# A change to a kernel

A Trainium2 kernel in raw Bass. Each change is traced through the code before it is run; then its result is given, and at the end why.

## The inputs

The reference program's inputs, by name, type and shape:

~~~text
x: float32 [32, 64, 512]
ctx_1024: float32 [32, 1601, 512]
L0_xattn_w_sim: float32 [1536]
L0_xattn_b_sim: float32 [1]
L0_xattn_W_qv: float32 [2048, 512]
L0_xattn_b_qv: float32 [512]
L0_attn_decay: float32 [512]
L0_attn_Wr: float32 [512, 512]
L0_attn_br: float32 [512]
L0_attn_Wg: float32 [512, 512]
L0_attn_bg: float32 [512]
L0_attn_Wo: float32 [512, 512]
L0_attn_bo: float32 [512]
L0_attn_ln_w: float32 [512]
L0_attn_ln_b: float32 [512]
L0_ffn_gate_w: float32 [8, 512]
L0_ffn_gate_up_proj: float32 [8, 512, 1024]
L0_ffn_down_proj: float32 [8, 512, 512]
~~~

## The kernel

This version passes the check below. Parts that the changes do not touch are left out, as marked.

~~~python
from contextlib import ExitStack
import concourse.bass as bass
from concourse import mybir
F32 = mybir.dt.float32
F32R = mybir.dt.float32r
BF16 = mybir.dt.bfloat16
I32 = mybir.dt.int32
U32 = mybir.dt.uint32
ALU = mybir.AluOpType
ACT = mybir.ActivationFunctionType
AX = mybir.AxisListType
P = 128
# ... lines 13 to 15 left out
        self.B, self.L, self.D = x.shape
# ... lines 17 to 19 left out
        self.C = self.D // P
        self.PAIRS = self.N // P
# ... lines 22 to 35 left out
Q = 32
# ... lines 37 to 48 left out
def turn(bank, name, p, step):
    if step == "first":
        return FIRST_TURNS[bank].index(name)
    order = LAST_TURNS if step == "last" else FULL_TURNS
    return len(FIRST_TURNS[bank]) + p * len(FULL_TURNS[bank]) + order[bank].index(name)
def before(p):
# ... lines 55 to 61 stand in the diff
    sems = []
    with ExitStack() as stack:
        def sb(name, shape, dt=F32):
            return stack.enter_context(nc.sbuf_tensor(name, shape, dt))
        def sem(name):
            sems.append(nc.alloc_semaphore(name=name))
            return sems[-1]
        ctx_two = [[x2[:, b * TWO:(b + 1) * TWO, :] for b in range(2)], [sb(f"ctx_two{b}", [P, TWO, D]) for b in range(2)]]
        ctx_one = [sb(f"ctx_one{b}", [P, ONE, D]) for b in range(2)]
        qr = x2[:, 2 * TWO:2 * TWO + C, :].rearrange("p c (e i) -> p (c e) i", e=QUADS)
# ... lines 72 to 76 left out
        xb = [sb(f"xb{s}", [P, D]) for s in range(2)]
# ... lines 78 to 112 left out
        T = [stack.enter_context(nc.psum_tensor(f"T{s}", [P, 512], F32)) for s in range(2)]
        O = stack.enter_context(nc.psum_tensor("O", [P, 512], F32))
        Y = stack.enter_context(nc.psum_tensor("Y", [P, 512], F32))
# ... lines 116 to 121 left out
        ctx_one_in = [sem(f"ctx_one_in{i}") for i in range(len(PARTS_ONE))]
# ... lines 123 to 129 stand in the diff
        rstd_ready, nr_ready = sem("rstd_ready"), sem("nr_ready")
# ... lines 131 to 154 left out
        x1_ready = sem("x1_ready")
        def first(p):
            return isinstance(p, int) and p == 0
# ... lines 158 to 176 left out
        def _(sp):
# ... lines 178 to 192 left out
            with nc.allow_non_contiguous_dma(reason="two small weight vectors, a column for each block of 32"):
                for a in range(QUADS):
                    rows = slice(a * Q, (a + 1) * Q)
# ... lines 196 to 211 left out
            def step(p, s, load, store):
                nxt = p + 1 if isinstance(p, int) else sp.snap(p + 1)
                if load:
                    after = p + 2 if isinstance(p, int) else sp.snap(p + 2)
                if store:
                    prev = p - 1 if isinstance(p, int) else sp.snap(p - 1)
                    sp.wait_ge(x1_ready, p)
                    sp.dma_start(x1[prev], xb[1 - s][:]).then_inc(x1_out, 16)
                for i in range(len(PARTS_ONE)):
                    sp.wait_ge(av_one, len(PARTS_ONE) * p + i + 1)
                    load_part(i, nxt)
                if load:
                    sp.wait_ge(av_done, p + 1)
                    load_two(s, after)
                    sp.wait_ge(hc_ready, p + 2)
                    sp.wait_ge(xb_ready, p + 2)
                    load_x(after)
            step(0, 0, True, False)
            with sp.Fori(0, (PAIRS - 4) // 2) as i:
                step(2 * i + 1, 1, True, True)
                step(2 * i + 2, 0, True, True)
            step(PAIRS - 3, 1, True, True)
            step(PAIRS - 2, 0, False, True)
            sp.wait_ge(av_done, PAIRS - 1)
            sp.wait_ge(x1_out, 16 * (PAIRS - 2))
            ahead.load(sp)
# ... lines 238 to 245 stand in the diff
                pool.memset(ctx_one[b][64:96, ONE - 1, :], 0.0).then_inc(tail_zero, 1)
# ... lines 247 to 263 left out
            def body(p, s, step, loads):
                f = p + 1
                if step == "full":
                    if first(p):
                        pool.wait_ge(wqv_in, 32)
                    own_weights(p, 0)
                    own_weights(p, 1)
                if step != "last":
                    if later(f, 2):
                        pool.wait_ge(x1_out, 16 * (f - 1))
                    pool.wait_ge(x_in, 16 * (f + 1))
                    pool.tensor_tensor(xb[1 - s if step != "first" else 0][:], x_sb[:], bqv_b[:], ALU.add).then_inc(xb_ready, 1)
                if step == "full":
                    own_weights(p, 2)
                    own_weights(p, 3)
                if loads is not None:
                    power(f + 1)
# ... lines 281 to 284 left out
        def _(pe):
# ... lines 286 to 292 left out
            def turn_probs(q, p, step):
# ... lines 294 to 297 left out
                for i in range(n):
                    pos = AV_ORDER[n0 + i]
                    rows = tile_rows(pos)
# ... lines 301 to 308 left out
            def spread_queries(f, fs):
                pe.wait_ge(hcT_ready, f + 1)
                for e in range(QUADS):
                    rows = slice(e * Q, (e + 1) * Q)
# ... lines 313 to 333 left out
            def values(p, s, step):
                pe.wait_ge(hqh_ready, p)
                for n, pos in enumerate(AV_ORDER):
# ... lines 337 to 345 left out
                    for b in range(2):
                        rows = tile_rows(pos)
                        src, i = context(s, b, pos)
# ... lines 349 to 406 left out
        def _(act):
            copy = nc.scalar.copy
# ... lines 409 to 421 left out
            def queries(f, e):
                act.wait_ge(q_full, QUADS * f + e + 1)
                for c in range(C):
                    k = c * QUADS + e
                    act.activation(qr[:, k, :], S[:, e, c * P:(c + 1) * P], ACT.Identity,
                                   scale=w3R[:, k:k + 1], bias=w2R[:, k:k + 1]).then_inc(q_ready, 1)
            def body(p, s, step, loads):
# ... lines 429 to 464 left out
                if front:
# ... lines 466 to 470 left out
                    def exp(i, a0, a1, pos, n, w):
                        act.activation(probs4[:, a0:a1, pos:pos + n, 0:w], S4[:, a0:a1, pos:pos + n, 0:w], ACT.Exp, bias=nmx[:, 0:1],
                                       accum_out=z4[:, i:i + 1]).then_inc(exp_done, 1)
# ... lines 474 to 478 left out
                    drain_probs(act, copy, 1, p, step)
                    drain_probs(act, copy, 2, p, step)
                    drain_probs(act, copy, 3, p, step)
                if loads is not None:
                    tokens(f + 1, s if back else 1)
            for e in range(QUADS):
                rows = slice(e * Q, (e + 1) * Q)
                act.copy(spread[rows, :].rearrange("p (a s) -> p a s", a=QUADS),
                         ident[rows, None, rows].to_broadcast([Q, QUADS, Q])).then_inc(spread_ready, 1)
# ... lines 488 to 491 left out
        def _(dve):
            copy = nc.vector.tensor_copy
            dve.wait_ge(const_in, 176)
            def norm_stats(f):
# ... lines 496 to 500 left out
                dve.bn_aggr(mv[:], stats[:]).then_inc(stat_done, 1)
# ... lines 502 to 510 stand in the diff
                if loads is not None:
                    dve.wait_ge(ctx_two_in[fs], 32 * loads)
# ... lines 513 to 534 left out
            def body(p, s, step, loads):
                front, back = step != "last", step != "first"
                f, fs = p + 1, (1 - s) if back else 0
                if front:
                    dve.wait_ge(hc_ready, f + 1)
                    dve.wait_ge(tcol_ready, f)
                    dve.tensor_tensor_reduce(out=f3[:].rearrange("p c i -> p (c i)"), in0=tok_rows[:], in1=w1_b[:], scale=1.0, scalar=0.0,
                                             op0=ALU.mult, op1=ALU.add, accum_out=s1[:]).then_inc(s1_ready, 1)
# ... lines 543 to 592 left out
                if front:
# ... lines 594 to 596 left out
                    if loads is not None:
                        turn_ahead(f + 1, s if back else 1, loads, (0,))
                    drain_probs(dve, copy, 0, p, step)
# ... lines 600 to 603 left out
                    dve.reciprocal(rz[:], zsum[:]).then_inc(rz_ready, 1)
# ... lines 605 to 611 stand in the diff
                dve.tensor_tensor(f3[:], hcT[s][:], T[0][:].rearrange("p (c i) -> p c i", c=C),
# ... lines 613 to 618 left out
def make_identity(nc, ident):
    with nc.semaphore("ident_zero") as ident_zero, nc.Block() as block:
        @block.gpsimd
        def _(pool):
            pool.memset(ident[:], 0.0).then_inc(ident_zero, 1)
# ... lines 624 to 626 left out
class RecurrenceWeights:
    def __init__(self, nc, sh, Wr, Wo, decay, ln_w, ln_b, bo, gate_w, stack):
        def sb(name, shape):
            return stack.enter_context(nc.sbuf_tensor(name, shape, F32))
        self.Wr, self.Wo = (sb(n, [P, sh.C, sh.D]) for n in ("wr_rows", "wo_rows"))
        self.ln_w, self.ln_b, self.bo = (sb(n, [P, sh.D]) for n in ("lnw_b", "lnb_b", "bo_b"))
        self.gate_w = sb("gw", [sh.E, sh.D])
        self.decay = sb("dec_h", [P, P])
        self.transfers = [(rows[:], src.rearrange("(k p) d -> p k d", p=P)) for rows, src in ((self.Wr, Wr), (self.Wo, Wo))]
        self.transfers += [(rows[:], bcast_row(src)) for rows, src in ((self.ln_w, ln_w), (self.ln_b, ln_b), (self.bo, bo))]
        self.transfers += [(self.gate_w[:], gate_w)]
        self.transfers += [(self.decay[c * sh.B:(c + 1) * sh.B, :],
# ... lines 639 to 652 stand in the diff
class GatesAhead:
    def __init__(self, nc, sh, x1, Wg, x2, stack):
        self.tiles = 8
        self.wg_rows = x2[:, self.tiles:self.tiles + sh.C, :]
        self.x_in, self.w_in = (stack.enter_context(nc.semaphore(n)) for n in ("gates_x_in", "gates_w_in"))
        self.transfers = [(self.wg_rows, Wg.rearrange("(k p) d -> p k d", p=P), self.w_in),
                          (x2[:, 0:self.tiles, :], x1[0:self.tiles].rearrange("k p d -> p k d"), self.x_in)]
# ... lines 660 to 666 stand in the diff
        def sb(name, shape, dt=F32):
            return stack.enter_context(nc.sbuf_tensor(name, shape, dt))
        def sem(name):
            return stack.enter_context(nc.semaphore(name))
        wg_rows = ahead.wg_rows
# ... lines 672 to 676 left out
        xt = rt.x2
# ... lines 678 to 683 left out
        u, cc = rw.u, rw.c
# ... lines 685 to 687 left out
        mhalf = sb("g_mhalf", [P, 1])
# ... lines 689 to 694 stand in the diff
        uc_out = rw.uc_out
# ... lines 696 to 704 left out
        xnH_ready, xnL_ready = sem("g_xnH_ready"), sem("g_xnL_ready")
        z_full = sem("g_z_full")
        zt_ready = sem("g_zt_ready")
        z_ready = sem("g_z_ready")
# ... lines 709 to 715 stand in the diff
        @block.sync
        def _(sp):
# ... lines 718 to 724 stand in the diff
            def store(k, s):
                base = bass.ds(k * P, P) if isinstance(k, int) else bass.ds(sp.snap(k * P), P)
# ... lines 727 to 729 left out
                sp.dma_start(c_rows[base], cc[s][:].rearrange("p (c e) -> p c e", c=C)).then_inc(uc_out[s], 16)
# ... lines 731 to 736 stand in the diff
            pool.wait_ge(half_set, 1)
# ... lines 738 to 756 left out
            def step(k, m, stored):
                if not (isinstance(k, int) and k + 2 >= TILES):
                    power(k + 2, m % 2)
                if not (isinstance(k, int) and k + 1 >= TILES):
                    less_br(k + 1, (m + 1) % 4)
                if later(k, 2):
                    c_product(k - 2, (m - 2) % 4, stored)
# ... lines 764 to 777 left out
        def _(pe):
            pe.wait_ge(ahead.w_in, 16)
# ... lines 780 to 784 left out
            def turn(k, s):
                pe.wait_ge(xn_ready, k + 1)
                if later(k, 2):
                    pe.wait_ge(xnL_ready, k - 1)
                for c in range(C):
                    last = pe.transpose(T[s][:, c * P:(c + 1) * P], xn[s][:, c * P:(c + 1) * P], ident[:])
                last.then_inc(xT_full, 1)
            def gates(k, s):
                pe.wait_ge(xnL_ready, k + 1)
                if later(k, 2):
                    pe.wait_ge(zt_ready, k - 1)
                for c in range(C):
                    pe.matmul(Z[s][:], xnH[s][:, c, :], wgH[:, c, :], start=(c == 0), stop=False)
                    pe.matmul(Z[s][:], xnH[s][:, c, :], wgL[:, c, :], start=False, stop=False)
                    last = pe.matmul(Z[s][:], xnL[s][:, c, :], wgH[:, c, :], start=False, stop=(c == C - 1))
                last.then_inc(z_full, 1)
# ... lines 801 to 820 stand in the diff
                act.wait_ge(wT_full, k + 1)
                act.copy(wgH[:, :, k * P:(k + 1) * P], WT[k][:].rearrange("p (c e) -> p c e", c=C)).then_inc(wH_ready, 1)
            def norm(k, s):
                tile = xt[:, k if isinstance(k, int) else act.snap(k), :]
                act.wait_ge(ahead.x_in, 16)
# ... lines 826 to 829 left out
                act.activation(xn[s][:], tile, ACT.Identity, scale=rstd[s][:, 0:1], bias=nr[s][:, 0:1]).then_inc(xn_ready, 1)
            def drain(k, s):
# ... lines 832 to 834 left out
                act.copy(xnH[s][:], T[s][:].rearrange("p (c i) -> p c i", c=C)).then_inc(xnH_ready, 1)
# ... lines 836 to 840 left out
            def step(k, s):
                if not (isinstance(k, int) and k + 1 >= TILES):
                    drain(k + 1, 1 - s)
                if later(k, 1):
                    gate(k - 1, 1 - s)
                if not (isinstance(k, int) and k + 2 >= TILES):
                    norm(k + 2, s)
# ... lines 848 to 850 left out
            act.wait_ge(row_in, 48)
            act.activation(om_b[:], dec_b[:], ACT.Sigmoid).then_inc(om_done, 1)
            for k in range(4):
                step(k, k % 2)
# ... lines 855 to 866 stand in the diff
                dve.wait_ge(om_done, 1)
                dve.tensor_scalar(om_b[:], om_b[:], -1.0, 1.0, ALU.mult, ALU.add).then_inc(om_done, 1)
                dve.wait_ge(om_done, 2)
            def statistics(k, s):
                tile = xt[:, k if isinstance(k, int) else dve.snap(k), :]
                dve.wait_ge(ahead.x_in, 16)
                if later(k, MID):
                    dve.wait_ge(x_mid, 16)
                    dve.wait_ge(x_end, 16)
# ... lines 876 to 890 left out
            def low_x(k, s):
# ... lines 892 to 894 left out
                dve.tensor_tensor(xnL[s][:], T[s][:].rearrange("p (c i) -> p c i", c=C), xnH[s][:].bitcast(F32),
                                  ALU.subtract).then_inc(xnL_ready, 1)
# ... lines 897 to 901 left out
            def u_product(k, s, stored):
                dve.wait_ge(z_ready, k + 1)
                if later(k, 2):
# ... lines 905 to 921 stand in the diff
                    statistics(k + 3, 1 - s)
                gate(k, s)
# ... lines 924 to 932 left out
            with dve.Fori(2, TILES // 2 - 2) as i:
                step(2 * i, 0, i - 1)
                step(2 * i + 1, 1, i - 1)
            for k in range(TILES - 4, TILES):
# ... lines 937 to 944 stand in the diff
        self.tiles = (2 * sh.N + sh.E * (P - 1)) // P
        self.spare = self.tiles - 2 * sh.N // P
        self.rows = sh.E * self.region + self.spare * P
        tiles, E = sh.N // P, sh.E
        def sb(name, shape, dt=F32):
            return stack.enter_context(nc.sbuf_tensor(name, shape, dt))
        self.x2 = x2
# ... lines 952 to 961 left out
def recurrence(nc, sh, ident, x1, u_d, c_d, rw, rt, ex):
    D, C, E, B = sh.D, sh.C, sh.E, sh.B
    TILES, ST = sh.N // P, P // B
# ... lines 965 to 967 left out
    with ExitStack() as stack:
        def sb(name, shape, dt=F32):
            return stack.enter_context(nc.sbuf_tensor(name, shape, dt))
        def sem(name):
            return stack.enter_context(nc.semaphore(name))
# ... lines 973 to 981 stand in the diff
        df_h = sb("df_h", [P, P])
# ... lines 983 to 987 left out
        ut = [sb(f"ut{s}", [P, ST, P]) for s in range(2)]
        ct = [sb(f"ct{s}", [P, ST, P]) for s in range(2)]
# ... lines 990 to 1005 left out
        ahead, equal = sb("ahead", [P, E, E]), sb("equal", [P, E, E])
# ... lines 1007 to 1018 left out
        more = sb("more", [P, E, TILES])
# ... lines 1020 to 1030 left out
        Wb = [psum(f"Wb{s}") for s in range(2)]
        zero_set, zero_out = sem("zero_set"), sem("zero_out")
# ... lines 1033 to 1041 stand in the diff
        wo_done, xp_ready, x2_ready = sem("wo_done"), sem("xp_ready"), sem("x2_ready")
        st3_done, ln3_ready, rs3_ready = sem("st3_done"), sem("ln3_ready"), sem("rs3_ready")
# ... lines 1044 to 1048 left out
        block = stack.enter_context(nc.Block())
        x1_tiles = x1.rearrange("k p d -> (k p) d").rearrange("(b k t) d -> k t b d", t=ST, k=TILES)
        def first(k):
            return isinstance(k, int) and k == 0
        def k1(k):
            return isinstance(k, int) and k == 1
        def has(j):
            return not isinstance(j, int) or 0 <= j < TILES
        def walk(eng, body):
            for k in range(TILES):
# ... lines 1059 to 1078 stand in the diff
            AHEAD = TILES - 2
            first_unwritten = sh.N // P
            unwritten = [range(first_unwritten + i, rt.tiles, AHEAD) for i in range(AHEAD)]
# ... lines 1082 to 1108 stand in the diff
            pool.memset(mhalf[:], -0.5).then_inc(consts, 1)
# ... lines 1110 to 1147 left out
            def add_bo(j, s, half, loads):
                cols = slice(half * D // 2, (half + 1) * D // 2)
                if half == 0:
                    pool.wait_ge(x_in[s], 16 * loads)
                if first(j):
                    pool.wait_ge(bo_ready, 1)
                pool.tensor_tensor(xt[s][:, cols], xt[s][:, cols], bo_b[:, cols], ALU.add).then_inc(xp_ready, 1)
            def body(k, n, scan, loads):
# ... lines 1156 to 1168 left out
                for st in range(ST):
                    if not (st == 0 and first(k)):
# ... lines 1171 to 1177 stand in the diff
                        pool.wait_ge(gd_done, t)
                        pool.tensor_tensor(g[:], gd[:], ct[s][:, st, :], ALU.add).then_inc(g_ready, 1)
                    half = st - 2 if k == 1 else st
                    if 0 <= half < 2 and has(k - 1):
                        add_bo(k - 1, 1 - s, half, bo_loads)
                    if st == 2 and has(k - 1):
                        power2(k - 1, 1 - s)
                    if st == 3 and has(k - 2):
                        power3(k - 2)
                    if st in (1, 2) and has(k - 5):
                        pool.wait_ge(pred_full, ST * k + st)
# ... lines 1189 to 1193 left out
        def _(pe):
            def turn_weight(n):
                pe.wait_ge(w_permuted, n + 1)
                if n >= 2:
                    pe.wait_ge(wo_ready, n - 1)
                for c in range(C):
                    last = pe.transpose((Yb, XT)[n % 2][:, c * P:(c + 1) * P], w_perm[n % 2][:, c, :], ident[:])
                last.then_inc(wo_full, 1)
            def bo_product(c):
                pe.wait_ge(bo_step, c + 1)
                pe.matmul(Bo[:, c * P:(c + 1) * P], bo_col[:, c:c + 1].to_broadcast([P, P]), ident[:],
                          start=True, stop=True).then_inc(bo_full, 1)
            def turn_router():
                pe.wait_ge(rw.loaded, rw.all_loaded)
# ... lines 1208 to 1210 left out
            def predict(k, s, st):
                pe.wait_ge(yT_ready, ST * k + st)
                src, prev = (yT[s], st - 1) if st else (yT[1 - s], ST - 1)
# ... lines 1214 to 1261 left out
            def body(k, n, scan, loads):
                s = n % 2
                for st in range(ST):
                    if scan and not (st == 0 and first(k)):
                        predict(k, s, st)
                    if first(k) and st == 2 or k1(k) and st == 0:
                        turn_weight(2 if first(k) else 3)
                        bo_product(2 if first(k) else 3)
                    if k1(k) and st == 1:
                        turn_router()
                    if has(k - 1):
                        if st == 0 and not scan:
                            pe.wait_ge(yT_ready, ST * k)
                        for c in ((), (0,), (1,), (2, 3))[st] if k1(k) else (st,):
                            wo_chunk(k - 1, 1 - s, c)
                        if st == 0:
                            turn_y(k - 1, 1 - s)
                    if st == 1 and has(k - 3):
                        turn_xn3(k - 3, (n - 3) % RING)
                    if has(k - 3) and scan and st >= 2:
                        logits(k - 3, (2 * st - 4, 2 * st - 3))
                    if has(k - 3) and not scan and st == 2:
                        logits(k - 3, range(C))
                    if st == 3 and has(k - 4):
                        prefix(k - 4)
# ... lines 1287 to 1293 left out
        def _(act):
            act.wait_ge(rw.loaded, rw.all_loaded)
            act.activation(df_h[:], dec_h[:], ACT.Sigmoid).then_inc(df_ready, 1)
            def take_wo(k):
                act.wait_ge(wo_full, k + 1)
                act.copy(WoT[:, :, k * P:(k + 1) * P],
                         (Yb, XT)[k % 2][:].rearrange("p (c e) -> p c e", c=C)).then_inc(wo_ready, 1)
            def take_router():
                act.wait_ge(router_full, 1)
                act.copy(gwT[:], Lg[:, 0:C * E].rearrange("p (c e) -> p c e", c=C)).then_inc(gwT_ready, 1)
            def take_xn3(j):
# ... lines 1305 to 1307 left out
                act.copy(xn3T[:], XT[:].rearrange("p (c i) -> p c i", c=C)).then_inc(xn3T_ready, 1)
# ... lines 1309 to 1312 left out
            def norm3(k, n, loads):
                tile = rt.x2[:, idx(act, k - 2), :]
                act.wait_ge(rs3_ready, 2 * (k - 1))
                if has(k - 6):
                    act.wait_ge(x_scattered[n % 2], scattered(k, loads))
                act.activation(xn3[(n - 2) % RING][:], tile, ACT.Identity, scale=rs3[:, 0:1], bias=nr3[:, 0:1]).then_inc(xn3_ready, 1)
            def body(k, n, scan, loads):
                if first(k):
                    for c in range(2, C):
                        take_wo(c)
                if k1(k):
                    take_router()
                if has(k - 3):
                    take_xn3(k - 3)
                if scan and has(k - 3):
                    exp(k - 3)
                if has(k - 2):
# ... lines 1330 to 1335 stand in the diff
            walk(act, body)
# ... lines 1337 to 1364 stand in the diff
                dve.drain()
                dve.bn_aggr(mv[:], st[:]).then_inc(done, 1)
# ... lines 1367 to 1375 left out
            def residual(j, s):
# ... lines 1377 to 1380 left out
                dve.scalar_tensor_tensor(tile, Wb[s][:], rs2[s][:, 0:1], xt[s][:], ALU.mult, ALU.add).then_inc(x2_ready, 1)
            def stats3(j):
                tile = rt.x2[:, idx(dve, j), :]
                dve.wait_ge(bo_ready, 1)
# ... lines 1385 to 1393 left out
            def compare_experts(j):
# ... lines 1395 to 1401 left out
                dve.tensor_tensor(ahead[:], other, this, ALU.is_gt).then_inc(top_step, 1)
# ... lines 1403 to 1405 left out
                dve.tensor_tensor(ahead[:], ahead[:], equal[:], ALU.add).then_inc(top_step, 1)
            def rank_experts(j):
# ... lines 1408 to 1410 left out
                dve.tensor_reduce(rank, ahead[:], axis=AX.X, op=ALU.add).then_inc(top_step, 1)
# ... lines 1412 to 1415 left out
            def row_places(k, n, loads):
# ... lines 1417 to 1428 left out
                if has(k - 6):
                    dve.wait_ge(x_scattered[n % 2], scattered(k, loads))
# ... lines 1431 to 1438 stand in the diff
                    dve.wait_ge(pred_full, t)
                    dve.tensor_tensor(m[:], Pb[:, 0:P], ut[s][:, st, :], ALU.mult).then_inc(m_done, 1)
                    dve.wait_ge(m_done, t)
                    dve.wait_ge(g_ready, t)
                    dve.tensor_tensor(H[:], g[:], m[:], ALU.subtract).then_inc(h_ready, 1)
                dve.wait_ge(h_ready, t + 1)
                dve.transpose(yT[s][:, :, st, :], H[:]).then_inc(yT_ready, 1)
            def body(k, n, scan, loads):
                s = n % 2
                if scan:
# ... lines 1449 to 1455 stand in the diff
                    compare_experts(k - 4)
# ... lines 1457 to 1463 stand in the diff
                    stats2(k - 1)
                if scan and has(k - 4):
                    rank_experts(k - 4)
                if scan:
# ... lines 1468 to 1474 stand in the diff
                    compare_experts(k - 4)
                    rank_experts(k - 4)
# ... lines 1477 to 1483 stand in the diff
                    row_places(k, n, loads)
# ... lines 1485 to 1536 left out
def experts(nc, sh, ident, ex, rt, out):
    D, C, E, F, SLOTS, PARTS = sh.D, sh.C, sh.E, ex.F, ex.SLOTS, ex.PARTS
    TOKEN_TILES, ST = sh.N // P, P // sh.B
# ... lines 1540 to 1542 left out
    TILES = rt.tiles
    assert TILES % 2 == 1
    with ExitStack() as stack:
        def sb(name, shape, dt=F32):
            return stack.enter_context(nc.sbuf_tensor(name, shape, dt))
        def sem(name):
            return stack.enter_context(nc.semaphore(name))
        def psum(name):
            return stack.enter_context(nc.psum_tensor(name, [P, 512], F32))
        xt = [sb(f"f_xt{s}", [P, D]) for s in range(2)]
# ... lines 1553 to 1574 left out
        g_full, sg_ready, u_full, h_ready = sem("f_g_full"), sem("sg_ready"), sem("f_u_full"), sem("f_h_ready")
# ... lines 1576 to 1593 left out
        def _(sp):
# ... lines 1595 to 1598 left out
            def store(t, s):
                rows = bass.ds(t * P if isinstance(t, int) else sp.snap(t * P), P)
                sp.wait_ge(y_ready, t + 1)
                sp.dma_start(rt.y_rows[rows, :], yt[s][:]).then_inc(y_out[s], 16)
            def body(t, s, more):
                if more:
                    sp.wait_ge(x_full, t + 1)
                    load(t + 2, s)
                if later(t, 1):
                    store(t - 1, 1 - s)
# ... lines 1609 to 1707 left out
            def body(t, s, n):
                slot = entry(pe, rt.slot_i, t, 0, SLOTS - 1)
                parts = entry(pe, rt.part_i, t, 0, PARTS * (E - 1))
                pe.wait_ge(xL_ready, t + 1)
                pe.wait_ge(w_parts, pe.snap(parts + GATE + 1))
                if later(t, 1):
                    pe.wait_ge(sg_ready, t)
                product(G, xH[s], xL[s], slot, GATE).then_inc(g_full, 1)
                if later(t, 1):
                    turn_h(t - 1)
                if not later(t, 1):
                    turn_x(t + 1, 1 - s, n)
                pe.wait_ge(w_parts, pe.snap(parts + UP + 1))
                product(U, xH[s], xL[s], slot, UP).then_inc(u_full, 1)
                if later(t, 1) and n is not None:
                    turn_x(t + 1, 1 - s, n)
                if later(t, 1):
                    down(t - 1)
# ... lines 1726 to 1746 left out
            def body(t, s, more):
                act.wait_ge(g_full, t + 1)
                act.wait_ge(h_ready, t)
                act.activation(sg[:], G[:], ACT.Silu).then_inc(sg_ready, 1)
                if later(t, 1):
                    take_h(t - 1)
                if more:
                    take_x(t + 1, 1 - s)
# ... lines 1755 to 1770 left out
        def _(dve):
# ... lines 1772 to 1797 left out
            def body(t, s, stored, more):
                if later(t, 1):
                    low_h(t - 1)
                else:
                    low_x(t + 1, 1 - s)
                gate(t)
                if later(t, 1) and more:
                    low_x(t + 1, 1 - s)
                if later(t, 1):
                    take_y(t - 1, 1 - s, stored)
# ... lines 1808 to 1885 left out
            def first(k):
                x2 = rt.x2[:, k, :]
                dve.scalar_tensor_tensor(x2, y[k], weight[0][:, k:k + 1], x2, ALU.mult, ALU.add).then_inc(first_added, 1)
            def second(k):
                x2 = rt.x2[:, k, :]
# ... lines 1891 to 1894 left out
                dve.scalar_tensor_tensor(x2, y[TOKEN_TILES + k], weight[1][:, k:k + 1], x2, ALU.mult, ALU.add).then_inc(dve_added, 1)
# ... lines 1896 to 1899 left out
def program(nc, x, ctx, w_sim, b_sim, W_qv, b_qv, decay, Wr, br, Wg, bg, Wo, bo, ln_w, ln_b, gate_w, gate_up, down, out):
    sh = Shapes(x, ctx, gate_w)
    C = sh.C
    x1 = nc.dram_tensor("x1", (sh.PAIRS, P, sh.D), F32, kind="Internal").ap()
    u_d = nc.dram_tensor("u", (C * sh.B, sh.L, P), F32, kind="Internal").ap()
    c_d = nc.dram_tensor("c", (C * sh.B, sh.L, P), F32, kind="Internal").ap()
    with ExitStack() as stack:
        ident = stack.enter_context(nc.sbuf_tensor("ident", [P, P], F32))
# ... lines 1908 to 1920 stand in the diff
        "L0_attn_decay", "L0_attn_Wr", "L0_attn_br", "L0_attn_Wg", "L0_attn_bg", "L0_attn_Wo", "L0_attn_bo",
# ... lines 1922 to 1936 left out
~~~

## The check

Each version is built for the chip and then run in the instruction-level simulator with its race detector on. The run must end, and the outputs must be finite and agree with the reference within bounds. A version can fail by a data race, a semaphore race, a deadlock, NaN or inf, wrong values, a read of memory that it has not written, or a refusal by the build. The simulator fills memory that was never written with NaN and refuses most reads of bytes that still belong to an earlier tile.

## Change 1, to the kernel above

~~~diff
--- before.py
+++ after.py
@@ -55,7 +55,7 @@
     return p - 1, "first" if isinstance(p, int) and p == 0 else "full"
 def later(p, n):
     return not isinstance(p, int) or p >= n
-def cross_attention(nc, sh, ident, x, ctx, w_sim, b_sim, W_qv, b_qv, x1, x2, ahead):
+def cross_attention(nc, sh, ident, x, ctx, w_sim, b_sim, W_qv, b_qv, x1, x1_out, x2, ahead):
     D, C, JT, JMAIN, JTAIL, PAIRS = sh.D, sh.C, sh.JT, sh.JMAIN, sh.JTAIL, sh.PAIRS
     ONE = JT - TWO
     DB = D // Q
@@ -123,7 +123,6 @@
         tail_zero = sem("tail_zero")
         turned = sem("turned")
         av_one = sem("av_one")
-        x1_out = sem("x1_out")
         consts = sem("consts")
         stat_done = sem("stat_done")
         ln_ready = sem("ln_ready")
@@ -238,8 +237,8 @@
             sp.wait_ge(x1_ready, PAIRS - 1)
             sp.dma_start(x1[PAIRS - 2], xb[0][:]).then_inc(x1_out, 16)
             sp.wait_ge(x1_ready, PAIRS)
-            sp.dma_start(x1[PAIRS - 1], xb[1][:]).then_inc(x1_out, 16)
-            sp.wait_ge(x1_out, 16 * PAIRS)
+            sp.dma_start(x1[PAIRS - 1], x2[:, PAIRS - 1, :]).then_inc(x1_out, 16)
+            sp.wait_ge(x1_out, 16 * (PAIRS - 1))
         @block.gpsimd
         def _(pool):
             for b in range(2):
@@ -502,9 +501,10 @@
                 dve.wait_ge(stat_done, f + 1)
                 dve.tensor_scalar(ve[:], mv[:, 1:2], LN_EPS, None, ALU.add).then_inc(ln_ready, 1)
                 dve.tensor_scalar(nmean[:], mv[:, 0:1], -1.0, None, ALU.mult).then_inc(ln_ready, 1)
-            def add_x(p, s):
+            def add_x(p, s, step):
+                rows = x2[:, PAIRS - 1, :] if step == "last" else xb[s][:]
                 dve.wait_ge(y_done, p + 1)
-                dve.tensor_tensor(xb[s][:], Y[:], xb[s][:], ALU.add).then_inc(x1_ready, 1)
+                dve.tensor_tensor(rows, Y[:], xb[s][:], ALU.add).then_inc(x1_ready, 1)
             def turn_tiles(pos, n, src, i, b):
                 return dve.transpose(ctxT[:, pos:pos + n, b], src[:, i:i + n, :].rearrange("p t (k r) -> p t k r", r=Q))
             def turn_ahead(f, fs, loads, turns):
@@ -605,7 +605,7 @@
                     if loads is not None:
                         turn_ahead(f + 1, s if back else 1, None, (1, 2))
                 if back:
-                    add_x(p, s)
+                    add_x(p, s, step)
             def second_factor(p, s, step):
                 dve.wait_ge(hqT_ready, p + 1)
                 dve.wait_ge(hcb_done, p + 1)
@@ -639,14 +639,31 @@
                             decay[c * P:(c + 1) * P].rearrange("(o d) -> o d", o=1).to_broadcast([sh.B, P])) for c in range(sh.C)]
         self.WrT = sb("WrT", [P, sh.C, sh.D])
         self.w_perm = [sb(f"w_perm{i}", [P, sh.C, P]) for i in range(2)]
+        self.w_scaled = sb("w_scaled", [P, sh.D])
+        self.w_sum, self.w_nmean, self.bo_col = (sb(n, [P, sh.C]) for n in ("w_sum", "w_nmean", "bo_col"))
+        self.w_permuted, self.bo_step, self.wo_step, self.wo_full = (
+            stack.enter_context(nc.semaphore(n)) for n in ("w_permuted", "bo_step", "wo_step", "wo_full"))
         self.loaded = stack.enter_context(nc.semaphore("recurrence_w_in"))
         self.u, self.c = ([sb(f"g_{n}{s}", [P, sh.D]) for s in range(2)] for n in "uc")
         self.uc_out = [stack.enter_context(nc.semaphore(f"uc_out{s}")) for s in range(2)]
         self.all_out = 32 * (sh.N // P // 2)
         self.all_loaded = 16 * len(self.transfers)
-    def permuted(self, n, src):
-        r = self.decay.shape[0] // 4
-        return self.w_perm[n % 2][:].rearrange("p q (c r) -> p q c r", r=r), src.rearrange("p (c q r) -> p q c r", q=4, r=r)
+    def permuted(self, src):
+        return src.rearrange("p (c q r) -> p q c r", q=4, r=self.decay.shape[0] // 4)
+    def scale_bo(self, dve, k):
+        dve.tensor_tensor_reduce(out=self.w_scaled[:], in0=self.Wo[:, k], in1=self.ln_b[:], scale=1.0, scalar=0.0,
+                                 op0=ALU.mult, op1=ALU.add, accum_out=self.bo_col[:, k:k + 1]).then_inc(self.bo_step, 1)
+    def scale_wo(self, dve, k):
+        dve.wait_ge(self.bo_step, k + 1)
+        dve.tensor_tensor_reduce(out=self.w_scaled[:], in0=self.Wo[:, k], in1=self.ln_w[:], scale=1.0, scalar=0.0,
+                                 op0=ALU.mult, op1=ALU.add, accum_out=self.w_sum[:, k:k + 1]).then_inc(self.wo_step, 1)
+        dve.wait_ge(self.wo_step, 2 * k + 1)
+        dve.tensor_scalar(self.w_nmean[:, k:k + 1], self.w_sum[:, k:k + 1], -1.0 / self.ln_w.shape[1], None, ALU.mult).then_inc(self.wo_step, 1)
+        dve.wait_ge(self.wo_step, 2 * k + 2)
+        if k >= 2:
+            dve.wait_ge(self.wo_full, k - 1)
+        dst = self.w_perm[k % 2][:].rearrange("p q (c r) -> p q c r", r=self.decay.shape[0] // 4)
+        dve.tensor_scalar(dst, self.permuted(self.w_scaled[:]), self.w_nmean[:, k:k + 1], None, ALU.add).then_inc(self.w_permuted, 1)
     def load(self, eng):
         for dst, src in self.transfers:
             eng.dma_start(dst, src).then_inc(self.loaded, 16)
@@ -660,7 +677,7 @@
     def load(self, eng):
         for dst, src, done in self.transfers:
             eng.dma_start(dst, src).then_inc(done, 16)
-def recurrence_gates(nc, sh, ident, x1, bg, br, decay, u_d, c_d, rw, rt, ahead):
+def recurrence_gates(nc, sh, ident, x1, x1_out, bg, br, decay, u_d, c_d, rw, rt, ahead):
     D, C, N = sh.D, sh.C, sh.N
     TILES = N // P
     with ExitStack() as stack:
@@ -689,6 +706,7 @@
         T = [stack.enter_context(nc.psum_tensor(f"g_T{s}", [P, 512], F32)) for s in range(2)]
         Z = [stack.enter_context(nc.psum_tensor(f"g_Z{s}", [P, 512], F32)) for s in range(2)]
         WT = T + Z
+        WR = [stack.enter_context(nc.psum_tensor(f"g_W{n}", [P, 512], F32)) for n in range(C)]
         row_in = sem("g_row_in")
         x_mid, x_end = sem("g_x_mid"), sem("g_x_end")
         MID, END = ahead.tiles, ahead.tiles + C
@@ -709,7 +727,7 @@
         xm_ready = sem("g_xm_ready")
         u_ready = sem("g_u_ready")
         c_ready = sem("g_c_ready")
-        wr_permuted, wr_full, wr_ready = sem("wr_permuted"), sem("wr_full"), sem("wr_ready")
+        wr_full, wr_ready = sem("wr_full"), sem("wr_ready")
         block = stack.enter_context(nc.Block())
         u_rows = u_d.rearrange("(c b) l e -> (b l) c e", c=C)
         c_rows = c_d.rearrange("(c b) l e -> (b l) c e", c=C)
@@ -718,7 +736,7 @@
             sp.dma_start(bg_b[:], bcast_row(bg)).then_inc(row_in, 16)
             sp.dma_start(br_b[:], bcast_row(br)).then_inc(row_in, 16)
             sp.dma_start(dec_b[:], bcast_row(decay)).then_inc(row_in, 16)
-            sp.dma_start(xt[:, END:TILES, :], x1[END:TILES].rearrange("k p d -> p k d")).then_inc(x_end, 16)
+            sp.dma_start(xt[:, END:TILES - 1, :], x1[END:TILES - 1].rearrange("k p d -> p k d")).then_inc(x_end, 16)
             rw.load(sp)
             sp.wait_ge(wT_full, C)
             sp.dma_start(xt[:, MID:END, :], x1[MID:END].rearrange("k p d -> p k d")).then_inc(x_mid, 16)
@@ -731,6 +749,7 @@
             with sp.Fori(0, TILES // 2) as i:
                 store(2 * i, 0)
                 store(2 * i + 1, 1)
+            sp.wait_ge(x1_out, 16 * TILES)
         @block.gpsimd
         def _(pool):
             pool.memset(mhalf[:], -0.5).then_inc(half_set, 1)
@@ -801,20 +820,22 @@
             turn(0, 0)
             turn(1, 1)
             gates(0, 0)
-            with pe.Fori(0, TILES // 2 - 1) as i:
+            def turn_wr(n):
+                for q in range(C):
+                    last = pe.transpose(WR[n][:, q * P:(q + 1) * P], rw.permuted(rw.Wr[:, n])[:, q], ident[:])
+                last.then_inc(wr_full, 1)
+            with pe.Fori(0, TILES // 2 - 3) as i:
                 turn(2 * i + 2, 0)
                 gates(2 * i + 1, 1)
                 turn(2 * i + 3, 1)
                 gates(2 * i + 2, 0)
+            pe.wait_ge(rw.loaded, rw.all_loaded)
+            for n in range(C):
+                k = TILES - C + n
+                turn(k, k % 2)
+                gates(k - 1, (k - 1) % 2)
+                turn_wr(n)
             gates(TILES - 1, 1)
-            pe.wait_ge(xnL_ready, TILES)
-            for n in range(C):
-                pe.wait_ge(wr_permuted, n + 1)
-                if n >= 2:
-                    pe.wait_ge(wr_ready, n - 1)
-                for c in range(C):
-                    last = pe.transpose(T[n % 2][:, c * P:(c + 1) * P], rw.w_perm[n % 2][:, c, :], ident[:])
-                last.then_inc(wr_full, 1)
         @block.scalar
         def _(act):
             for k in range(C):
@@ -855,12 +876,17 @@
             with act.Fori(2, TILES // 2 - 1) as i:
                 step(2 * i, 0)
                 step(2 * i + 1, 1)
-            for k in (TILES - 2, TILES - 1):
-                step(k, k % 2)
+            def take_wr(n):
+                act.wait_ge(wr_full, n + 1)
+                act.copy(rw.WrT[:, :, n * P:(n + 1) * P], WR[n][:].rearrange("p (c e) -> p c e", c=C)).then_inc(wr_ready, 1)
+            step(TILES - 2, 0)
+            take_wr(0)
+            take_wr(1)
+            step(TILES - 1, 1)
+            take_wr(2)
+            take_wr(3)
             gate(TILES - 1, 1)
-            for n in range(C):
-                act.wait_ge(wr_full, n + 1)
-                act.copy(rw.WrT[:, :, n * P:(n + 1) * P], T[n % 2][:].rearrange("p (c e) -> p c e", c=C)).then_inc(wr_ready, 1)
+            act.wait_ge(wr_ready, C)
         @block.vector
         def _(dve):
             def one_minus_decay():
@@ -905,17 +931,9 @@
                     dve.wait_ge(c_ready, k - 1)
                     dve.wait_ge(uc_out[s], 32 * stored)
                 dve.tensor_tensor(u[s][:], z[s][:], om_b[:], ALU.mult).then_inc(u_ready, 1)
-            def permute_wr(n):
-                dve.wait_ge(rw.loaded, rw.all_loaded)
-                if n >= 2:
-                    dve.wait_ge(wr_full, n - 1)
-                dst, rows = rw.permuted(n, rw.Wr[:, n])
-                dve.tensor_copy(dst, rows).then_inc(wr_permuted, 1)
             def step(k, s, stored):
                 if later(k, 2):
                     u_product(k - 2, s, stored)
-                if isinstance(k, int) and k == TILES - 1:
-                    permute_wr(0)
                 if not (isinstance(k, int) and k + 1 >= TILES):
                     low_x(k + 1, 1 - s)
                 if not (isinstance(k, int) and k + 3 >= TILES):
@@ -937,8 +955,9 @@
                 step(k, k % 2, (k - 2) // 2)
             for k in (TILES - 2, TILES - 1):
                 u_product(k, k % 2, k // 2)
-                permute_wr(k - TILES + 3)
-            permute_wr(3)
+            dve.wait_ge(rw.loaded, rw.all_loaded)
+            rw.scale_bo(dve, 0)
+            rw.scale_wo(dve, 0)
 class Routing:
     def __init__(self, nc, sh, x2, stack):
         self.region = P + sh.N
@@ -973,9 +992,7 @@
         def psum(name):
             return stack.enter_context(nc.psum_tensor(name, [P, 512], F32))
         w_perm, WrT = rw.w_perm, rw.WrT
-        w_scaled = sb("w_scaled", [P, D])
-        w_sum, w_nmean = sb("w_sum", [P, C]), sb("w_nmean", [P, C])
-        bo_col = sb("bo_col", [P, C])
+        bo_col = rw.bo_col
         gwT = sb("gwT", [P, C, E])
         xt = rw.c
         lnw_b, lnb_b, bo_b, gw, dec_h = rw.ln_w, rw.ln_b, rw.bo, rw.gate_w, rw.decay
@@ -1033,9 +1050,10 @@
         uc_in = [sem(f"uc_in{s}") for s in range(2)]
         x_in = [sem(f"r_x_in{s}") for s in range(2)]
         consts, df_ready = sem("r_consts"), sem("df_ready")
-        w_permuted, router_full, gwT_ready = sem("w_permuted"), sem("router_full"), sem("gwT_ready")
-        bo_step, bo_full, bo_ready = sem("bo_step"), sem("bo_full"), sem("bo_ready")
-        wo_step, wo_full, wo_ready = sem("wo_step"), sem("wo_full"), sem("wo_ready")
+        w_permuted, bo_step, wo_full = rw.w_permuted, rw.bo_step, rw.wo_full
+        router_full, gwT_ready = sem("router_full"), sem("gwT_ready")
+        bo_full, bo_ready = sem("bo_full"), sem("bo_ready")
+        wo_ready, c_first = sem("wo_ready"), sem("c_first")
         pred_full, m_done, gd_done, g_ready = sem("pred_full"), sem("m_done"), sem("gd_done"), sem("g_ready")
         h_ready, yT_ready = sem("h_ready"), sem("yT_ready")
         y_full, st2_done, ln2_ready, rs2_ready = sem("y_full"), sem("st2_done"), sem("ln2_ready"), sem("rs2_ready")
@@ -1059,20 +1077,23 @@
                 body(k, k % RING, True, k // 2 + 1)
             for k in range(TILES, TILES + LAG):
                 body(k, k % RING, False, None)
+        def uc_loaded(s, loads):
+            return 32 * loads - (16 if s == 0 else 0)
         def scattered(k, loads):
             return 32 * ((k - 4) // 2 if isinstance(k, int) else loads - 3)
         def idx(eng, k):
             return k if isinstance(k, int) else eng.snap(k)
+        def load_uc(eng, k, s):
+            steps = bass.ds(k * ST, ST)
+            eng.dma_start(ut[s][:], u_d[:, steps, :]).then_inc(uc_in[s], 16)
+            eng.dma_start(ct[s][:], c_d[:, steps, :]).then_inc(uc_in[s], 16)
         @block.sync
         def _(sp):
-            def load_uc(k, s):
-                steps = bass.ds(k * ST, ST) if isinstance(k, int) else bass.ds(sp.snap(k * ST), ST)
-                sp.dma_start(ut[s][:], u_d[:, steps, :]).then_inc(uc_in[s], 16)
-                sp.dma_start(ct[s][:], c_d[:, steps, :]).then_inc(uc_in[s], 16)
             for s in range(2):
                 sp.wait_ge(rw.uc_out[s], rw.all_out)
-            load_uc(0, 0)
-            load_uc(1, 1)
+            sp.dma_start(ct[0][:], c_d[:, 0:ST, :]).then_inc(c_first, 16)
+            sp.dma_start(ut[0][:], u_d[:, 0:ST, :]).then_inc(uc_in[0], 16)
+            load_uc(sp, 1, 1)
             def load_x(k, s):
                 sp.dma_start(xt[s][:], x1_tiles[k]).then_inc(x_in[s], 16)
             pads = [e * rt.region for e in range(E)] + [E * rt.region + i * P for i in range(rt.spare)]
@@ -1082,27 +1103,25 @@
             def load_ahead(k):
                 if k == 0:
                     sp.wait_ge(zero_set, 1)
+                else:
+                    sp.wait_ge(h_ready, ST * k)
                 for r in pads[k::AHEAD]:
                     sp.dma_start(rt.x_rows[r:r + P, :], zero[:]).then_inc(zero_out, 16)
                 for t in unwritten[k]:
                     sp.dma_start(rt.y_rows[t * P:(t + 1) * P, :], zero[:]).then_inc(zero_out, 16)
                 if 0 < k <= ex.SLOTS * ex.PARTS:
                     ex.load(sp, (k - 1) // ex.PARTS, (k - 1) % ex.PARTS)
-            def body(k, s, more):
-                nxt = k + 2 if isinstance(k, int) else sp.snap(k + 2)
+            def body(k, s):
                 cur = idx(sp, k)
                 if later(k, 2):
                     sp.wait_ge(x2_ready, k - 1)
                 load_x(cur, s)
-                if more:
-                    sp.wait_ge(h_ready, ST * k + ST)
-                    load_uc(nxt, s)
             assert ex.SLOTS * ex.PARTS < AHEAD
             for k in range(AHEAD):
-                body(k, k % 2, True)
+                body(k, k % 2)
                 load_ahead(k)
             for k in range(TILES - 2, TILES):
-                body(k, k % 2, False)
+                body(k, k % 2)
             sp.wait_ge(zero_out, 16 * (len(pads) + sum(len(u) for u in unwritten)))
         @block.gpsimd
         def _(pool):
@@ -1171,7 +1190,7 @@
                         t = ST * k + st
                         pool.wait_ge(h_ready, t)
                         if st == 0:
-                            pool.wait_ge(uc_in[s], 32 * loads)
+                            pool.wait_ge(uc_in[s], uc_loaded(s, loads))
                         if st == 1 and has(k - 5):
                             pool.wait_ge(places_ready, k - 4)
                         pool.tensor_tensor(gd[:], H[:], df_h[:], ALU.mult).then_inc(gd_done, 1)
@@ -1330,6 +1349,9 @@
                     norm3(k, n, loads)
                 if not scan and has(k - 3):
                     exp(k - 3)
+                if k + 2 < TILES:
+                    act.wait_ge(h_ready, ST * k + ST)
+                    load_uc(act, k + 2, n % 2)
             for c in range(2):
                 take_wo(c)
             act.wait_ge(df_ready, 1)
@@ -1337,28 +1359,12 @@
             act.activation(nmx_silu[:], mhalf[:], ACT.Silu)
         @block.vector
         def _(dve):
-            def scale_bo(k):
-                dve.tensor_tensor_reduce(out=w_scaled[:], in0=rw.Wo[:, k], in1=lnb_b[:], scale=1.0, scalar=0.0,
-                                         op0=ALU.mult, op1=ALU.add, accum_out=bo_col[:, k:k + 1]).then_inc(bo_step, 1)
-            def scale_wo(k):
-                dve.wait_ge(bo_step, k + 1)
-                dve.tensor_tensor_reduce(out=w_scaled[:], in0=rw.Wo[:, k], in1=lnw_b[:], scale=1.0, scalar=0.0,
-                                         op0=ALU.mult, op1=ALU.add, accum_out=w_sum[:, k:k + 1]).then_inc(wo_step, 1)
-                dve.wait_ge(wo_step, 2 * k + 1)
-                dve.tensor_scalar(w_nmean[:, k:k + 1], w_sum[:, k:k + 1], -1.0 / D, None, ALU.mult).then_inc(wo_step, 1)
-                dve.wait_ge(wo_step, 2 * k + 2)
-                if k >= 2:
-                    dve.wait_ge(wo_full, k - 1)
-                dst, src = rw.permuted(k, w_scaled[:])
-                dve.tensor_scalar(dst, src, w_nmean[:, k:k + 1], None, ALU.add).then_inc(w_permuted, 1)
             def add_lnb():
                 dve.wait_ge(bo_full, C)
                 dve.tensor_tensor(bo_b[:], bo_b[:], Bo[:], ALU.add).then_inc(bo_ready, 1)
-            for k in range(2):
-                if k:
-                    dve.wait_ge(w_permuted, k)
-                scale_bo(k)
-                scale_wo(k)
+            dve.wait_ge(w_permuted, 1)
+            rw.scale_bo(dve, 1)
+            rw.scale_wo(dve, 1)
             dve.wait_ge(consts, 6 + 2 * E)
             def norm_stats(src, st, mv, ve, nm, done, ready, j):
                 dve.bn_stats(st[:], src)
@@ -1431,8 +1437,10 @@
                 dve.tensor_copy(pl_i[n % 2][:], plf[:]).then_inc(places_ready, 1)
             def scan_step(k, s, st, loads):
                 t = ST * k + st
-                if st == 0:
-                    dve.wait_ge(uc_in[s], 32 * loads)
+                if first(k):
+                    dve.wait_ge(*((uc_in[s], uc_loaded(s, loads)) if st else (c_first, 16)))
+                elif st == 0:
+                    dve.wait_ge(uc_in[s], uc_loaded(s, loads))
                 if st == 0 and first(k):
                     dve.tensor_copy(H[:], ct[s][:, st, :]).then_inc(h_ready, 1)
                 else:
@@ -1449,7 +1457,7 @@
                     scan_step(k, s, 0, loads)
                 if first(k):
                     dve.wait_ge(w_permuted, 2)
-                    scale_bo(2)
+                    rw.scale_bo(dve, 2)
                 if has(k - 2):
                     residual(k - 2, s)
                 if scan and has(k - 4):
@@ -1457,7 +1465,7 @@
                 if scan:
                     scan_step(k, s, 1, loads)
                 if first(k):
-                    scale_wo(2)
+                    rw.scale_wo(dve, 2)
                 if k1(k):
                     add_lnb()
                 if has(k - 1):
@@ -1468,7 +1476,7 @@
                     scan_step(k, s, 2, loads)
                 if first(k):
                     dve.wait_ge(w_permuted, 3)
-                    scale_bo(3)
+                    rw.scale_bo(dve, 3)
                 if has(k - 2):
                     stats3(k - 2)
                 if not scan and has(k - 4):
@@ -1477,7 +1485,7 @@
                 if scan:
                     scan_step(k, s, 3, loads)
                 if first(k):
-                    scale_wo(3)
+                    rw.scale_wo(dve, 3)
                 if has(k - 3):
                     top_logit(k - 3)
                 if has(k - 4):
@@ -1908,13 +1916,14 @@
         make_identity(nc, ident)
         x2 = stack.enter_context(nc.sbuf_tensor("x2", [P, sh.N // P, sh.D], F32))
         ahead = GatesAhead(nc, sh, x1, Wg, x2, stack)
+        x1_out = stack.enter_context(nc.semaphore("x1_out"))
         cross_attention(nc, sh, ident, x.rearrange("(p b) l d -> p (b l) d", b=2), ctx.rearrange("(p b) j d -> p b j d", b=2),
-                        w_sim, b_sim, W_qv, b_qv, x1, x2, ahead)
+                        w_sim, b_sim, W_qv, b_qv, x1, x1_out, x2, ahead)
         rt = Routing(nc, sh, x2, stack)
         ex = Experts(nc, sh, gate_up, down, stack)
         with ExitStack() as inner:
             rw = RecurrenceWeights(nc, sh, Wr, Wo, decay, ln_w, ln_b, bo, gate_w, inner)
-            recurrence_gates(nc, sh, ident, x1, bg, br, decay, u_d, c_d, rw, rt, ahead)
+            recurrence_gates(nc, sh, ident, x1, x1_out, bg, br, decay, u_d, c_d, rw, rt, ahead)
             recurrence(nc, sh, ident, x1, u_d, c_d, rw, rt, ex)
         experts(nc, sh, ident, ex, rt, out)
 _INS = ["x", "ctx_1024", "L0_xattn_w_sim", "L0_xattn_b_sim", "L0_xattn_W_qv", "L0_xattn_b_qv",
~~~

### Trace

1. The hunks, in order.
- `cross_attention` takes `x1_out` as a parameter. The local semaphore goes, and `program` now creates it.
- The last x1 store reads `x2[:, PAIRS - 1, :]` instead of `xb[1]`. The closing wait falls from `16 * PAIRS` to `16 * (PAIRS - 1)`.
- `add_x` gets `step` and writes x2's last tile on "last".
- `RecurrenceWeights` gains `w_scaled`, `w_sum`, `w_nmean`, `bo_col`, four semaphores, `scale_bo` and `scale_wo`. `permuted` now returns only the source view.
- Gates: four PSUM banks `WR`; `x_end` load cut to `END:TILES - 1`; final `x1_out` wait; PE loop shortened with `turn_wr`; ACT `take_wr`; DVE `permute_wr` removed and `scale_bo/scale_wo(0)` added.
- Recurrence: shared semaphores, `c_first`, `uc_loaded`, and u/c loads moved from SP to ACT. SP waits on h_ready in `load_ahead`. DVE starts at weight 1.

2. Sizes. `decay[c * sh.B:(c + 1) * sh.B, :]` over C blocks fills 128 partitions. `ctx` and `x` are split with b=2, so PAIRS = N // P, the same number as TILES in gates. Tile `PAIRS - 1` of x2 is therefore tile `TILES - 1` of `xt = rt.x2`, and its 128 rows are the rows `x1[PAIRS - 1]` receives.

3. Who writes x2's last tile before gates read it? `dve.tensor_tensor(rows, Y[:], xb[s][:], ALU.add)` with `step == "last"` does, in the previous block. `ctx_two[0]` and `qr` lie in tiles 0 to 2*TWO + C, and `qr` reaches the last tile. Lines 72 to 76 are left out, so another view over the last tile cannot be excluded or shown. The printed lines show no conflict.

4. Is the last store ordered against later writes of its source? The store may still be in flight at the end of cross attention. Gates only read the tile, and two reads do not conflict. The first later writer is `residual` in recurrence, after gates' SP line `sp.wait_ge(x1_out, 16 * TILES)`. That is the full total of TILES stores, so every byte has been read and landed. The recurrence's loads through `x1_tiles` are covered by the same line.

5. The shortened wait. Before these stores SP runs `sp.wait_ge(x1_out, 16 * (PAIRS - 2))` with stores 0 to PAIRS-3 issued, which is a full count. Then come `x1[PAIRS - 2]` from `xb[0]`, `sp.wait_ge(x1_ready, PAIRS)`, and `x1[PAIRS - 1]` from x2. No x1_out wait stands between the two, so both can be in flight on one semaphore. With PAIRS = 16 the counter starts at 224 and finally reaches 256; the new wait asks for 240.

6. Can other increments meet 240? Each store raises x1_out through up to 16 engines that finish independently. The Trainium skill's DMA page says that two DMAs in flight on one semaphore can satisfy the wait for the first through early completions of the second, and that completion is not FIFO per issuing engine. For instance, 10 increments from store 14 and 6 from store 15 give 240 while part of `x1[14]` has not landed. `x1_ready` orders only the issue of the second store against DVE, not the landing of the first.

7. Does anything depend on that wait? Gates' SP issues `sp.dma_start(xt[:, END:TILES - 1, :], x1[END:TILES - 1]...)`, which reads `x1[14]`. Its only ordering with store 14's landing is the 240 wait; the full 256 wait comes after gates' stores. The SBUF of `xb[0]` is also given back on this wait. The doubt does not close.

8. Do earlier x1_out waits have the same shape? The pool waits `16 * (f - 1)` for stores 0 to f-2. Store f-1 is issued in SP's `step(f)`, and `step(f - 1)` first waits `xb_ready, p + 2` = f+1, which the pool raises only after that x1_out wait. At every such wait the count is therefore the full total issued. The last `step` has `load` False, but the 16 * (PAIRS - 2) wait is again a full total. The new wait is the odd one.

9. PSUM in gates: T 2, Z 2 and WR 4 make 8 banks of 2 KiB, which is exactly the memory. No bank is shared between WR and T or Z, so removing the `xnL_ready, TILES` wait leaves no hazard there.

10. PE order: `Fori(0, TILES // 2 - 3)` is 5 trips. With the preceding `turn(0)`, `turn(1)`, `gates(0)`, it ends at turn 11 and gates 10. The tail does turn 12/gates 11, turn 13/gates 12, 14/13, 15/14, then gates 15. None is missed or doubled.
`turn_wr` reads `rw.Wr` after `rw.loaded` is full. The view `[:, q]` is 4 runs of 32 at step 128, the same order as the old copy into w_perm. It steps only within the partition, so dim 0 stays the partition dim. ACT's `take_wr(n)` waits n+1; PE never waits for it, so no cycle arises. ACT's `norm(15)` is in step 13 and `drain(15)` in step 14, both ahead of the takes.

11. DVE weights: bo_step is 1 and wo_step reaches 2 for k=0. For k=1 the waits are bo_step 2, wo_step 3 and 4. For k=2, `wo_full >= 1` protects w_perm[0]. Recurrence first waits `w_permuted, 1` before rewriting w_scaled. The counts close.

12. Recurrence loads. `uc_in[0]` gets 16 for ut[0], and each later load adds 32. `uc_loaded(0, 1)` is 16, and k=2 with loads=2 gives 48. DVE's step 0 at k=0 waits `c_first, 16` and reads only ct[0]; steps 1 to 3 wait uc_in 16 before reading ut[0]. The pool reads ct[0] after `h_ready, t`, which follows the c_first wait.
ACT reloads slot s after `h_ready, ST*k + ST`, past the last m and g. DVE's H of step 3 needs no ACT work beyond body k: take_wo(3) in ACT's body 0 needs PE's body 1 and yT_ready 4, which DVE gives without ACT's load. This closes.

13. Added SBUF is `w_scaled` at 2 KiB plus three small tiles, moved from recurrence to both phases. Gates' total cannot be formed.

14. Weighing: the remaining moves close. The one left open is the wait for 240 with two stores outstanding on `x1_out`. It is both an ambiguous wait and the only ordering for the read of `x1[PAIRS - 2]`. The ambiguity at the wait is met first, before the dependent load is issued. A detector that took one queue's DMAs as completing in order would let it through, but the DMA rules do not give that order. The forecast is a semaphore race on `x1_out` at the end of cross attention.

Verdict before the run: it fails with a semaphore race (chance of passing: 27 in 100).

### Result

The version was refused by the build.

~~~text
AssertionError: matmul: the stationary operand (lhsT) lowers to [[2048, 128], [128, 4], [1, 32]], which must be a [K, M] pattern with exactly one free dimension (got 3 dims including the partition dim); slice or rearrange lhsT so its free dims merge (the compiler back end: "RHS AP can only have one free dimension")
  line 1926, in program: recurrence_gates(nc, sh, ident, x1, x1_out, bg, br, decay, u_d, c_d, rw, rt, ahead)
  line 796, in recurrence_gates: @block.tensor
  line 837, in _: turn_wr(n)
  line 825, in turn_wr: last = pe.transpose(WR[n][:, q * P:(q + 1) * P], rw.permuted(rw.Wr[:, n])[:, q], ident[:])
~~~

## Trying a fix

The message says that the stationary operand of `turn_wr`'s transpose lowers to `[[2048, 128], [128, 4], [1, 32]]`: 128 partitions at the 2048-element row of `wr_rows`, then four runs of 32 at step 128. Two free dimensions remain where one is allowed. The change set it off by dropping `permute_wr`, whose copy made those columns contiguous, and passing `rw.permuted(rw.Wr[:, n])[:, q]` straight to PE. A repair can supply 128 adjacent columns in the same order. Loading Wr already permuted does so without restoring the copy; `scale_wo` still uses the view only on DVE. Separately, trace step 6's finding would remain behind this refusal: stores 14 and 15 both feed the wait for 240. That wait therefore moves before the last store.

~~~diff
--- before.py
+++ after.py
@@ -238,6 +238,6 @@
             sp.dma_start(x1[PAIRS - 2], xb[0][:]).then_inc(x1_out, 16)
             sp.wait_ge(x1_ready, PAIRS)
+            sp.wait_ge(x1_out, 16 * (PAIRS - 1))
             sp.dma_start(x1[PAIRS - 1], x2[:, PAIRS - 1, :]).then_inc(x1_out, 16)
-            sp.wait_ge(x1_out, 16 * (PAIRS - 1))
         @block.gpsimd
         def _(pool):
@@ -633,5 +633,8 @@
         self.gate_w = sb("gw", [sh.E, sh.D])
         self.decay = sb("dec_h", [P, P])
-        self.transfers = [(rows[:], src.rearrange("(k p) d -> p k d", p=P)) for rows, src in ((self.Wr, Wr), (self.Wo, Wo))]
+        self.transfers = [(self.Wo[:], Wo.rearrange("(k p) d -> p k d", p=P))]
+        self.transfers += [(self.Wr[:, k].rearrange("p (q c r) -> p q c r", q=4, c=sh.C)[:, :, c],
+                            Wr[k * P:(k + 1) * P, c * P:(c + 1) * P].rearrange("p (q r) -> p q r", q=4))
+                           for k in range(sh.C) for c in range(sh.C)]
         self.transfers += [(rows[:], bcast_row(src)) for rows, src in ((self.ln_w, ln_w), (self.ln_b, ln_b), (self.bo, bo))]
         self.transfers += [(self.gate_w[:], gate_w)]
@@ -823,5 +826,5 @@
             def turn_wr(n):
                 for q in range(C):
-                    last = pe.transpose(WR[n][:, q * P:(q + 1) * P], rw.permuted(rw.Wr[:, n])[:, q], ident[:])
+                    last = pe.transpose(WR[n][:, q * P:(q + 1) * P], rw.Wr[:, n, q * P:(q + 1) * P], ident[:])
                 last.then_inc(wr_full, 1)
             with pe.Fori(0, TILES // 2 - 3) as i:
~~~

Each stationary slice is now one contiguous run of 128, and the 16 block loads place columns in the old permuted order. `all_loaded` follows `len(self.transfers)`, so its count adjusts. The moved wait sees only complete stores, while the last store still stays in flight until gates' full wait. Risks are a left-out user expecting plain Wr rows, the SBUF total with `w_scaled` present in gates, and a hidden race elsewhere in this large change. Chance of passing: 76 in 100.

The patched version passed the check.

The pass confirms that contiguous slices of `Wr`, loaded permuted, satisfy the build; on a chip it was not run. The patch cures the operand, and `permute_wr` stays removed. It replaces one load of `Wr` by 16 with 32-element destination runs. The moved wait gives up the overlap of the last two x1 stores, and no run tested that hunk alone. "The wait for 240" holds only for PAIRS = 16, which no printed line gives.

## Why change 1 failed

The deciding rule comes from the build's message: the data operand of `pe.transpose` is the stationary one, and its free dims must merge into one. Before the change, DVE's `permute_wr` protected these lines: it wrote the permuted view into `w_perm`, and PE transposed only `rw.w_perm[n % 2][:, c, :]`, which has a single free dimension.

On a chip. The build refuses this version, so no program exists and nothing reaches a chip.

The trace in hindsight. Step 10 went wrong. It saw the runs and closed with "It steps only within the partition, so dim 0 stays the partition dim." It tested the partition dimension and the element order, but assumed that TensorE takes any free pattern as its stationary operand. The removed copy was the clue, as were printed stationary operands such as `xnH[s][:, c, :]`, each with one free dimension.

Steps 5 to 7 found a separate hazard by the DMA rules: a wait below the full total with two stores outstanding on `x1_out`. The build stopped before any race could be reported, so no run shows what the detector would say of it. In the patched version the wait stands before the last store is issued, so it is a full total there. Ranking the race first overlooked that a build refusal precedes it. Step 14's "the remaining moves close" is false for the same reason as step 10: the operand of `turn_wr` had not been checked against the one free dimension.

The 240 of step 5 and the 5 trips of step 10 rest on PAIRS = TILES = 16, a value that no printed line gives.

To carry over. When a change removes a copy that staged a permuted view and feeds the view directly to `pe.transpose` or as lhsT, write the view as step and count pairs and check that its free dims merge into one.
